# A change to a kernel

A Trainium2 kernel in raw Bass. Each change is traced through the code before it is run; then its result is given, and at the end why.

## The inputs

From the reference program:

~~~python
kernel_name = 'mk_conv_attn_hybrid_d2_conv_nhwc128_8b78d5'
~~~

The reference program's inputs, by name, type and shape:

~~~text
x: float32 [4, 32, 128, 128]
L0_conv_key_w: float32 [1, 16, 16, 9, 2]
L0_conv_key_skip_w: float32 [1, 16]
L0_conv_key_skip_b: float32 [16]
L0_conv_query_w: float32 [1, 16, 16, 9, 2]
L0_conv_query_skip_w: float32 [1, 16]
L0_conv_query_skip_b: float32 [16]
L0_conv_value_w: float32 [1, 16, 16, 9, 2]
L0_conv_value_skip_w: float32 [1, 16]
L0_conv_value_skip_b: float32 [16]
L0_conv_proj_w: float32 [16, 1, 32, 17, 2]
L0_conv_proj_skip_w: float32 [16, 1]
L0_conv_proj_skip_b: float32 [1]
L0_conv_norm1_g: float32 [1]
L0_conv_norm1_b: float32 [1]
L0_conv_attn_norm_g: float32 [1]
L0_conv_attn_norm_b: float32 [1]
L0_conv_norm2_g: float32 [1]
L0_conv_norm2_b: float32 [1]
L0_conv_mixer_w1: float32 [1, 1, 32, 17, 2]
L0_conv_mixer_skip_w1: float32 [1, 1]
L0_conv_mixer_skip_b1: float32 [1]
L0_conv_mixer_norm_g1: float32 [1]
L0_conv_mixer_norm_b1: float32 [1]
L0_conv_mixer_w2: float32 [1, 1, 32, 17, 2]
L0_conv_mixer_skip_w2: float32 [1, 1]
L0_conv_mixer_skip_b2: float32 [1]
L0_conv_mixer_norm_g2: float32 [1]
L0_conv_mixer_norm_b2: float32 [1]
L0_conv_mixer_out_g: float32 [1]
L0_conv_mixer_out_b: float32 [1]
L1_attn_rotation_params: float32 [16384]
L1_attn_entangle_params: float32 [16384]
L1_attn_Wq: float32 [128, 128]
L1_attn_Wk: float32 [128, 128]
L1_attn_Wv: float32 [128, 128]
L1_ffn_router_w: float32 [128, 8]
L1_ffn_router_b: float32 [8]
L1_ffn_expert_w: float32 [8, 128, 128]
L1_ffn_expert_b: float32 [8, 128]
~~~

## The kernel

This version passes the check below. Parts that the changes do not touch are left out, as marked.

~~~python
from contextlib import ExitStack
import numpy as np
# ... lines 3 to 8 stand in the diff
P = 128
NB, NT, NH, NW = 4, 32, 128, 128
NI = NB * NT
HEADS = 16
K33 = 33
FQ = 2 * K33
K17 = 17
FM = 2 * K17
ROWS = 2 * K17
NM = ROWS * K17
# ... lines 19 to 21 left out
GRP = 4
NG = NI // GRP
# ... lines 24 to 26 left out
D = 128
SEQ = NT * NH
KT = SEQ // P
QC = 512
NQC = SEQ // QC
# ... lines 32 to 37 left out
def tables():
# ... lines 39 to 48 left out
    low = np.zeros((ROWS, K17))
# ... lines 50 to 52 left out
    low[0, 0] = 1
# ... lines 54 to 74 left out
class Chain:
    def __init__(self, eng, sem):
        self.eng, self.sem, self.n, self.off = eng, sem, 0, 0
    def step(self, ins):
        ins.then_inc(self.sem, 1)
        self.n += 1
        self.eng.wait_ge(self.sem, self.off + self.n)
    def enter(self, it, per):
        self.before, self.per = self.n, per
# ... lines 84 to 87 left out
        self.off = 0
def reached(eng, sem, value):
    if not (isinstance(value, int) and value <= 0):
        eng.wait_ge(sem, value)
def over(ap, axis, n):
    shape = list(ap.shape)
    return ap.unsqueeze(axis).to_broadcast(shape[:axis] + [n] + shape[axis:])
def semaphores(nc, held, stage, names):
    made = {n: nc.alloc_semaphore(f"{stage}_{n}") for n in names.split()}
    held.extend(made.values())
# ... lines 98 to 105 stand in the diff
    m.keep = keep
    m.ident = keep[:, 0:P]
    m.tie = keep[:, P:].rearrange("p (i j) -> p i j", i=EXPERTS)
    small = sb(ctx, "small", [P, 208])
    m.sc = small[:, 0:len(SCALARS)]
    m.skips = small[:, 32:96]
    m.biases = small[:, 96:144]
    m.col = small[:, 144:176]
    m.gram = small[:, 176:208]
    m.ps = [ctx.enter_context(nc.psum_tensor(f"bank{i}", [P, 512], F32)) for i in range(8)]
    with ExitStack() as l0:
        c0 = where['dft'][0]
        m.tab = sb(l0, "table", [P, where['var'][1] - c0])
        def tab(name, rows=P):
            lo, hi = where[name]
            return m.tab[0:rows, lo - c0:hi - c0]
        m.dft = tab('dft')
        m.dft17 = m.dft.rearrange("p (s k) -> p s k", s=2)[:, :, 0:K17]
        m.rows, m.cols, m.batch, m.low, m.var = tab('rows', FM), tab('cols', FM), tab('batch'), tab('low'), tab('var')
        pair = sb(l0, "pair", [P, 2, 2 * NM])
        m.wraw = pair[0:64, 0, :].rearrange("p (r k c) -> p r k c", r=ROWS, c=2)
        m.weff = pair[0:64, 1, :].rearrange("p (c m) -> p c m", c=2)
        m.feat = pair[:, 0, :].rearrange("p (x y) -> p x y", x=FM)
# ... lines 129 to 140 left out
        m.turned = r[:, :]
# ... lines 142 to 156 left out
    m.mixD = b[:, 2048:2176]
    m.mixT = b[:, 2176:2304]
    m.mixA = b[:, 2304:2432]
    m.score, m.expo, m.prob = (b[:, 10496 + 512 * i:11008 + 512 * i].rearrange("p (h s) -> p h s", h=HEADS)
                               for i in range(3))
    m.dcq = b[0:1, 12804:13316].rearrange("p (h s) -> p h s", h=HEADS)
    m.dck = b[0:1, 13316:15364].rearrange("p (h t) -> p h t", h=HEADS)
    m.wk = b[:, 15364:16384]
    m.zprod = b[:, 0:4096].rearrange("p (s k h t) -> p s k h t", s=2, k=4, h=4)
# ... lines 166 to 181 stand in the diff
        m.lnT = sb(l2, "normed_T", [P, 2, GRP, P])
        m.rw = sb(l2, "router_weights", [P, EXPERTS])
        m.rb = sb(l2, "router_biases", [P, EXPERTS])
        m.eb = sb(l2, "expert_biases", [EXPERTS, D])
        m.gT = sb(l2, "gates_T", [EXPERTS, 2, GRP, P])
        m.pa = sb(l2, "scaled_a", [P, 2, 4, D])
        m.pb = sb(l2, "scaled_b", [P, 2, 4, D])
        m.pc = sb(l2, "scaled_sum", [P, 2, 4, D])
        m.y = sb(l2, "group_result", [P, 2, GRP, D])
# ... lines 191 to 193 left out
        m.fac = sb(l2, "row_factors", [P, 4, NI])
    return m
def stage_tokens(nc, held, m, ins, tok, const):
    s = semaphores(nc, held, "tokens", "tables x weights cleared scalars v sums averaged added rooted stored ready")
    x = ins['x'].rearrange("b t h w -> (b t) h w")
    Q = NH // 4
    nt = m.keep.shape[1]
    with nc.Block() as block:
        @block.sync
        def _(sp):
            for q in range(4):
                sp.dma_start(m.a[:, q * Q:q * Q + Q, :], x[:, q * Q:q * Q + Q, :]).then_inc(s.x, 16)
            sp.wait_ge(s.ready, 1)
            for q in range(4):
                sp.dma_start(tok[:, q * Q:q * Q + Q, :], m.a[:, q * Q:q * Q + Q, :]).then_inc(s.stored, 16)
            sp.wait_ge(s.stored, 64)
        @block.gpsimd
        def _(pool):
            pool.memset(m.wraw, 0.0).then_inc(s.cleared, 1)
            pool.memset(m.mixw, 0.0).then_inc(s.cleared, 1)
            pool.memset(m.turned, 0.0)
        @block.scalar
        def _(act):
# ... lines 217 to 219 left out
            with nc.allow_non_contiguous_dma(reason="skip weights and biases, a few numbers"):
                for i, n in enumerate(SCALARS):
                    src = ins[n]
                    if len(src.shape) == 2:
                        src = src.rearrange("a b -> (a b)")
                    act.dma_start(m.sc[:, i:i + 1], src.partition_broadcast(P)).then_inc(s.scalars, 16)
                for i, n in enumerate(['query', 'key', 'value', 'proj']):
                    w = ins[f'L0_conv_{n}_skip_w'].rearrange("a b -> (a b)")
                    act.dma_start(m.skips[:, 16 * i:16 * i + 16], w.partition_broadcast(P)).then_inc(s.scalars, 16)
                    if n == 'proj':
                        w = ins['L0_conv_proj_w'][:, 0]
                        act.dma_start(m.wraw[48:64, 0:16], w[:, 0:16]).then_inc(s.weights, 16)
                        act.dma_start(m.wraw[48:64, K17 + 1:ROWS], w[:, 31:15:-1]).then_inc(s.weights, 16)
# ... lines 233 to 236 left out
                    act.dma_start(m.wraw[16 * i:16 * i + 16, 0:8, 0:9], w[:, 0:8]).then_inc(s.weights, 16)
                    act.dma_start(m.wraw[16 * i:16 * i + 16, K17 + 1:K17 + 9, 0:9], w[:, 15:7:-1])\
                        .then_inc(s.weights, 16)
                load_mixer(act, m, ins, 1, s.weights)
            act.wait_ge(s.added, 1)
            act.activation(m.spare[:, 320:352], m.spare[:, 320:352], ACT.Sqrt).then_inc(s.rooted, 1)
            act.wait_ge(s.added, 2)
            act.activation(m.col[:, 4:5], m.col[:, 3:4], ACT.Sqrt).then_inc(s.rooted, 1)
            act.wait_ge(s.tables, 32)
            act.wait_ge(s.weights, 16 * 10)
            act.wait_ge(s.scalars, 16 * (len(SCALARS) + 7))
        @block.tensor
        def _(pe):
            pe.wait_ge(s.tables, 32)
            pe.wait_ge(s.sums, 1)
            pe.matmul(m.ps[0][:, 0:32], m.batch, m.spare[:, 192:224], start=True, stop=True).then_inc(s.averaged, 1)
            pe.wait_ge(s.sums, 2)
            pe.matmul(m.ps[1][:, 0:32], m.batch, m.spare[:, 352:384], start=True, stop=True).then_inc(s.averaged, 1)
        @block.vector
        def _(vec):
# ... lines 257 to 260 left out
            sq = m.spare[:, 448:512].rearrange("p (g k) -> p g k", g=32)
# ... lines 262 to 277 left out
            vec.tensor_scalar(rstd, m.ps[1][:, 0:32], EPS, None, ALU.add).then_inc(s.added, 1)
            vec.wait_ge(s.rooted, 1)
# ... lines 280 to 291 left out
            vec.tensor_scalar(m.col[:, 3:4], m.col[:, 3:4], EPS, None, ALU.add).then_inc(s.added, 1)
            vec.wait_ge(s.rooted, 2)
# ... lines 294 to 298 left out
def load_mixer(eng, m, ins, i, sem):
    w = ins[f'L0_conv_mixer_w{i}'][0, 0]
    eng.dma_start(m.mixw[:, 0:16], w[0:16].partition_broadcast(P)).then_inc(sem, 16)
    eng.dma_start(m.mixw[:, K17 + 1:ROWS], w[31:15:-1].partition_broadcast(P)).then_inc(sem, 16)
def stage_forward(nc, held, m, tok):
    s = semaphores(nc, held, "forward", "in0 in1 in2 in3 first copied second scaled v")
# ... lines 305 to 308 left out
    with nc.Block() as block:
        @block.sync
        def _(sp):
            def body(it):
                for u in range(UN):
                    g = it * UN + u
                    reached(sp, s.first, g - UN + 1)
                    sp.dma_start(m.load[:, u], tok_img[:, bass.ds(g * GRP, GRP), :]).then_inc(arrived[u], 16)
            body(0)
            with sp.Fori(1, NG // UN) as it:
                body(it)
# ... lines 320 to 341 left out
        def _(act):
            with act.Fori(0, NG // UN) as it:
                for u in range(UN):
                    g = it * UN + u
                    act.wait_ge(s.first, g + 1)
                    act.copy(m.half33[:, bass.ds(g * GRP, GRP), :],
                             m.ps[u % 2][:, 0:GRP * FQ].rearrange("p (t x) -> p t x", t=GRP)).then_inc(s.copied, 1)
        @block.vector
        def _(vec):
            c = Chain(vec, s.v)
            for r in range(rounds):
                vec.wait_ge(s.second, r + 1)
                vec.tensor_scalar(m.ft[:, r * per:r * per + per, :].rearrange("p x y -> p (x y)"),
                                  m.ps[4 + r % 4][:, 0:per * FQ], m.col[:, 0:1], None, ALU.mult)\
                    .then_inc(s.scaled, 1)
            vec.wait_ge(s.scaled, rounds)
            c.step(vec.tensor_scalar(m.ft[:, 0, 0:1], m.ft[:, 0, 0:1], m.col[:, 1:2], None, ALU.add))
# ... lines 359 to 365 left out
    c.step(vec.scalar_tensor_tensor(out=im[:, 0:K17], in0=sc, scalar=-1.0, in1=cs, op0=ALU.mult, op1=ALU.subtract))
def stage_modes(nc, held, m):
    s = semaphores(nc, held, "modes", "v modes weights high turned copied gram")
    R2 = 2.0 ** 0.5
    wt = m.weff.rearrange("p c (r k) -> p c r k", r=ROWS)
# ... lines 371 to 458 left out
def stage_weights(nc, held, m):
    s = semaphores(nc, held, "weights", "v")
    w = weight_views(m)
    with nc.Block() as block:
        @block.vector
        def _(vec):
# ... lines 465 to 471 left out
            low = over(m.low, 2, HEADS)
# ... lines 473 to 516 left out
def stage_scores(nc, held, m):
    s = semaphores(nc, held, "scores", "v a p0 p1 p2 p3 used done sub exp cleared probs turned copied mixed mixc")
# ... lines 519 to 521 left out
    with nc.Block() as block:
        def operands(k, j):
            a, part = left[j]
# ... lines 525 to 573 left out
        def _(act):
            for k in range(LOWT):
                if k:
                    act.wait_ge(s.used, 4 * (k - 1) + 4)
                a, part = left[3]
# ... lines 579 to 611 left out
def stage_mix(nc, held, m, mix):
# ... lines 613 to 617 left out
    with nc.Block() as block:
# ... lines 619 to 649 left out
        def _(act):
            for k, (m0, n) in enumerate(MT):
                act.wait_ge(s.turned, k + 1)
                src = m.ps[k % 3][:, 0:2 * P].rearrange("p (c n) -> p c n", c=2)[:, :, 0:n]
                act.copy(m.modes[:, :, m0:m0 + n], src).then_inc(s.copied, 1)
            copy_coefficients(act, m, s, len(MT))
        @block.sync
        def _(sp):
            sp.wait_ge(s.added, NCH)
            for q in range(4):
                sp.dma_start(mix[:, 32 * q:32 * q + 32, :], m.a[:, 32 * q:32 * q + 32, :]).then_inc(s.stored, 16)
            sp.wait_ge(s.stored, 64)
        @block.vector
        def _(vec):
# ... lines 664 to 670 left out
            for i, (k, q) in enumerate(steps):
# ... lines 672 to 674 left out
                for j, (part, u) in enumerate([(0, w.ur), (1, w.ui), (0, w.ui), (1, w.ur)]):
                    src = m.ps[2 * (i % 3) + part][0:n, :].rearrange("p (h t) -> p h t", h=4)
                    ins = vec.tensor_tensor(m.zprod[0:n, i % 2, j], src, over(u[0:n, k, 4 * q:4 * q + 4], 2, P), ALU.mult)
# ... lines 678 to 707 left out
    return vec.scalar_tensor_tensor(out=g[:, 0, :, 1], in0=ip, scalar=-1.0, in1=im_, op0=ALU.mult, op1=ALU.subtract)
# ... lines 709 to 734 left out
def banked(m, bank):
    return m.ps[bank][:, :].rearrange("p (t w) -> p t w", t=GRP)
def stage_inverse(nc, held, m, kind, mix=None, ins=None):
# ... lines 738 to 858 left out
    sc1, bi1, sc2, bi2, sa, sb = (m.aff[:, i, :] for i in range(6))
# ... lines 860 to 863 left out
        def _(pe):
            pe.wait_ge(s.ones, 1)
            for i, src in enumerate([total, t]):
                pe.wait_ge(s.sums, i + 1)
                pe.matmul(m.ps[i][:, 0:P], ones, src, start=True, stop=True).then_inc(s.summed, 1)
        @block.scalar
        def _(act):
            for i, (dst, src) in enumerate([(root, var), (root2, t)][:2 if kind == 'proj' else 1]):
                act.wait_ge(s.added, i + 1)
                act.activation(dst, src if i else root, ACT.Sqrt).then_inc(s.rooted, 1)
# ... lines 874 to 906 left out
def stage_attended(nc, held, m):
    s = semaphores(nc, held, "attended", "normed staged first copied")
    with nc.Block() as block:
        @block.vector
        def _(vec):
            def step(t, u):
# ... lines 913 to 919 left out
                if live(g):
                    vec.wait_ge(s.first, g + 1)
                    vec.tensor_copy(m.half17[:, bass.ds(g * GRP, GRP), :],
                                    m.ps[u % 2][:, 0:GRP * FM].rearrange("p (t x) -> p t x", t=GRP))\
                        .then_inc(s.copied, 1)
            sweep(vec, step, 2)
        @block.scalar
        def _(act):
            def step(t, u):
                act.wait_ge(s.normed, t + 1)
                reached(act, s.first, t - 1)
                for j in range(GRP):
                    img = bass.ds(t * GRP + j, 1)
                    e = act.activation(m.ust[:, u % 2, j, :], m.b[:, img, :].rearrange("p a w -> p (a w)"), ACT.Identity,
                                       scale=m.aff[:, 2, img], bias=m.aff[:, 3, img])
                e.then_inc(s.staged, 1)
            sweep(act, step, 0)
        @block.tensor
        def _(pe):
            def step(t, u):
                pe.wait_ge(s.staged, t + 1)
                reached(pe, s.copied, t - 1)
                for j in range(GRP):
                    mm = pe.matmul(m.ps[u % 2][:, j * FM:j * FM + FM], m.ust[:, u % 2, j, :], m.dft17,
                                   start=True, stop=True)
                mm.then_inc(s.first, 1)
            sweep(pe, step, 0)
def stage_mixer(nc, held, m, i):
    s = semaphores(nc, held, f"mixer{i}", "v second added rooted coef turned copied")
# ... lines 949 to 953 left out
    var, root, fac, con = (m.col[:, 16 + j:17 + j] for j in range(4))
    with nc.Block() as block:
        @block.tensor
        def _(pe):
            for r, (lo, hi) in enumerate(rounds):
                for xf in range(lo, hi):
                    mm = pe.matmul(m.ps[r][:, (xf - lo) * FM:(xf - lo) * FM + FM], m.half17[:, :, xf], m.dft17,
                                   start=True, stop=True)
                mm.then_inc(s.second, 1)
            turn_coefficients(pe, m, s, 0)
        @block.scalar
        def _(act):
            act.wait_ge(s.added, 1)
            act.activation(root, var, ACT.Sqrt).then_inc(s.rooted, 1)
            copy_coefficients(act, m, s, 0)
        @block.vector
        def _(vec):
# ... lines 971 to 989 left out
            vec.tensor_scalar(var, var, EPS, None, ALU.add).then_inc(s.added, 1)
            vec.wait_ge(s.rooted, 1)
# ... lines 992 to 996 left out
def stage_residual(nc, held, m, ins):
    s = semaphores(nc, held, "residual", "in0 in1 in2 in3 normed partly whole")
# ... lines 999 to 1001 left out
    with nc.Block() as block:
        @block.sync
        def _(sp):
            def body(it):
                for u in range(UN):
                    g = it * UN + u
                    reached(sp, s.whole, g - UN + 1)
                    sp.dma_start(load[:, u], x_img[:, bass.ds(g * GRP, GRP), :]).then_inc(arrived[u], 16)
# ... lines 1010 to 1013 left out
        def _(act):
            def step(t, u):
                for j in range(GRP):
                    img = bass.ds(t * GRP + j, 1)
                    a = m.a[:, img, :].rearrange("p a w -> p (a w)")
                    e = act.activation(a, a, ACT.Identity, scale=m.aff[:, 0, img], bias=m.aff[:, 1, img])
                e.then_inc(s.normed, 1)
            sweep(act, step, 0)
        @block.gpsimd
        def _(pool):
            def body(it):
                for u in range(UN):
                    g = it * UN + u
                    pool.wait_ge(arrived[u], (it + 1) * 16)
                    pool.tensor_tensor(group(m.b, g), group(m.b, g), load[:, u], ALU.add).then_inc(s.partly, 1)
            with pool.Fori(0, NG // UN) as it:
                body(it)
        @block.vector
        def _(vec):
            def step(t, u):
                if live(t):
                    reached(vec, s.whole, t)
                    vec.wait_ge(s.normed, t + 1)
# ... lines 1037 to 1039 left out
                if live(g):
                    if isinstance(g, int) and g == NG - 1:
                        vec.wait_ge(s.whole, NG)
                    for j in range(GRP):
                        img = bass.ds(g * GRP + j, 1)
                        vec.bn_stats(m.stat[:, img, :], m.b[:, img, :])
            sweep(vec, step, 1)
def row_factors(vec, c, st, fac, factor, rooted):
    mean, dev, t, q = (fac[:, i, :] for i in range(4))
    vec.tensor_tensor(t, st[:, :, 1], st[:, :, 4], ALU.add)
    c.step(vec.tensor_tensor(dev, st[:, :, 1], st[:, :, 4], ALU.subtract))
    vec.tensor_scalar(mean, t, 0.5, None, ALU.mult)
    c.step(vec.tensor_scalar(dev, dev, 0.5, None, ALU.mult))
    c.step(vec.tensor_tensor(dev, dev, dev, ALU.mult))
    c.step(vec.tensor_tensor(q, st[:, :, 2], st[:, :, 5], ALU.add))
    c.step(vec.scalar_tensor_tensor(out=dev, in0=q, scalar=1.0 / D, in1=dev, op0=ALU.mult, op1=ALU.add))
    vec.tensor_scalar(dev, dev, EPS, None, ALU.add).then_inc(factor, 1)
# ... lines 1057 to 1068 stand in the diff
            for i, n in enumerate(names):
                src = ins[n]
                if len(src.shape) == 1:
                    src = src.rearrange("(d e) -> d e", d=D)
                sp.dma_start(raw[:, i, :], src).then_inc(s.loaded, 16)
# ... lines 1074 to 1079 stand in the diff
            pe.wait_ge(s.mapsc, 1)
            for i in (0, 1):
                mm = pe.matmul(m.ps[6][:, i * D:i * D + D], rawT[:, i, :], rawT[:, 2 + i, :], start=True, stop=True)
            mm.then_inc(s.maps, 1)
            def step(t, u):
                pe.wait_ge(s.staged, t + 1)
                reached(pe, s.copied, t - 1)
                for j in range(GRP):
                    mm = pe.transpose(m.ps[u % 2][:, j * P:j * P + P], ln[:, u % 2, j, :], m.ident)
                mm.then_inc(s.turnedr, 1)
            sweep(pe, step, 0)
        @block.scalar
        def _(act):
            act.wait_ge(s.factor, 1)
            act.activation(fac[:, 1], fac[:, 1], ACT.Sqrt).then_inc(s.rooted, 1)
            def step(t, u):
                act.wait_ge(s.turnedr, t + 1)
                act.copy(group(m.a, t), banked(m, u % 2)).then_inc(s.copied, 1)
            sweep(act, step, 0)
        @block.vector
        def _(vec):
            c = Chain(vec, s.v)
# ... lines 1102 to 1107 stand in the diff
            vec.wait_ge(s.maps, 1)
            vec.wait_ge(s.mapsc, 1)
            vec.tensor_copy(m.maps[:, 0:2, :].rearrange("p k d -> p (k d)"), m.ps[6][:, 0:2 * D])
            vec.tensor_copy(m.maps[:, 2, :], rawT[:, 4, :])
            def step(t, u):
                reached(vec, s.turnedr, t - 1)
                for j in range(GRP):
                    img = t * GRP + j
                    e = vec.tensor_scalar(ln[:, u % 2, j, :], m.b[:, bass.ds(img, 1), :], fac[:, 0, bass.ds(img, 1)],
                                          fac[:, 1, bass.ds(img, 1)], ALU.subtract, ALU.mult)
                e.then_inc(s.staged, 1)
# ... lines 1119 to 1266 stand in the diff
    out_img = out.rearrange("b t h w -> h (b t) w")
    ONE = 1
    stored = [s.stored0, s.stored1]
    with nc.Block() as block:
        @block.sync
        def _(sp):
            with nc.allow_non_contiguous_dma(reason="weights of the experts, once"):
                sp.dma_start(m.w8[:, :].rearrange("p (e c) -> p e c", e=EXPERTS),
                             ins['L1_ffn_expert_w'].rearrange("e d c -> d e c")).then_inc(s.loaded, 16)
                sp.dma_start(m.rw[:, :], ins['L1_ffn_router_w']).then_inc(s.loaded, 16)
                sp.dma_start(m.rb[:, :], ins['L1_ffn_router_b'].partition_broadcast(P)).then_inc(s.loaded, 16)
                sp.dma_start(m.eb[:, :], ins['L1_ffn_expert_b']).then_inc(s.loaded, 16)
            with sp.Fori(0, NG // 2) as it:
                for u in (0, 1):
                    g = it * 2 + u
                    sp.wait_ge(s.result, g + 1)
                    sp.dma_start(out_img[:, bass.ds(g * GRP, GRP), :], m.y[:, u]).then_inc(stored[u], 16)
# ... lines 1284 to 1286 left out
        def _(pe):
            pe.wait_ge(s.loaded, 64)
            def experts(g, u, tiles):
                for j in tiles:
# ... lines 1291 to 1296 left out
                    mm.then_inc(s.tiles, 1)
            def step(t, u):
                if live(t):
                    pe.wait_ge(s.normed, t + 1)
# ... lines 1301 to 1303 left out
                    mm.then_inc(s.turned, 1)
# ... lines 1305 to 1312 left out
                if live(t):
                    pe.wait_ge(s.copied, t + 1)
# ... lines 1315 to 1329 left out
        def _(act):
            act.wait_ge(s.factor, 1)
            act.activation(m.fac[:, 1], m.fac[:, 1], ACT.Sqrt).then_inc(s.rooted, 1)
            def scale(g, u, tiles):
                for j in tiles:
                    n = g * GRP + j
                    act.wait_ge(s.tiles, n + 1)
# ... lines 1337 to 1341 left out
            def step(t, u):
                if live(t):
                    act.wait_ge(s.turned, t + 1)
                    reached(act, s.tiles, (t - 1) * GRP)
                    act.copy(m.lnT[:, u % 2], banked(m, 0)).then_inc(s.copied, 1)
# ... lines 1347 to 1349 left out
                if live(t):
                    act.wait_ge(s.shifted, t + 1)
                    act.activation(m.gt[:, u % 2, 1], m.gt[:, u % 2, 1], ACT.Exp).then_inc(s.exp, 1)
# ... lines 1353 to 1360 left out
        def _(pool):
            with pool.Fori(0, NI // 2) as it:
                for u in (0, 1):
                    n = it * 2 + u
                    pool.wait_ge(s.scaled_a, n + 1)
                    pool.wait_ge(s.scaled_b, n + 1)
                    pool.wait_ge(s.reduced, ONE + it * 2)
                    pool.tensor_tensor(m.pc[:, u], m.pa[:, u], m.pb[:, u], ALU.add).then_inc(s.scaled_sum, 1)
        @block.vector
        def _(vec):
            c = Chain(vec, s.v)
            vec.sem_inc(s.reduced, ONE)
            vec.wait_ge(s.loaded, 64)
            row_factors(vec, c, m.st, m.fac, s.factor, s.rooted)
            def normed(t, u):
# ... lines 1376 to 1380 left out
                e.then_inc(s.normed, 1)
            def weigh(g, u, tiles, before):
                for j in tiles:
                    n = g * GRP + j
                    vec.wait_ge(s.tiles, n + 1)
                    reached(vec, s.scaled_sum, n - 1)
                    src = m.ps[4 + 2 * (j % 2)][:, :].rearrange("p (e c) -> p e c", e=4)
# ... lines 1388 to 1449 left out
        held = []
# ... lines 1451 to 1482 left out
def kernel(**inputs):
# ... lines 1484 to 1487 left out
    for name in NAMES:
        a = np.ascontiguousarray(inputs[name])
        arrays[f"in_{name}"] = a
        ins[name] = nc.dram_tensor(f"in_{name}", a.shape, mybir.dt.from_np(a.dtype), kind="ExternalInput").ap()
# ... lines 1492 to 1498 left out
~~~

## The check

Each version is built for the chip and then run in the instruction-level simulator with its race detector on. The run must end, and the outputs must be finite and agree with the reference within bounds. A version can fail by a data race, a semaphore race, a deadlock, NaN or inf, wrong values, a read of memory that it has not written, or a refusal by the build. The simulator fills memory that was never written with NaN and refuses most reads of bytes that still belong to an earlier tile.

## Change 1, to the kernel above

~~~diff
--- before.py
+++ after.py
@@ -3,6 +3,8 @@
 import concourse.bass as bass
 from concourse import mybir
 F32 = mybir.dt.float32
+F32R = mybir.dt.float32r
+F16 = mybir.dt.float16
 ALU = mybir.AluOpType
 ACT = mybir.ActivationFunctionType
 AX = mybir.AxisListType
@@ -98,8 +100,8 @@
     return Names(made)
 def memory(nc, ctx, where):
     m = Views()
-    def sb(scope, name, shape):
-        return scope.enter_context(nc.sbuf_tensor(name, shape, F32))
+    def sb(scope, name, shape, dtype=F32):
+        return scope.enter_context(nc.sbuf_tensor(name, shape, dtype))
     m.a = sb(ctx, "images_a", [P, NI, NW])
     m.b = sb(ctx, "images_b", [P, NI, NW])
     keep = sb(ctx, "keep", [P, where['tie'][1]])
@@ -166,16 +168,23 @@
     m.zsum = b[:, 4096:8192].rearrange("p (c h t) -> p c h t", c=2, h=HEADS)
     m.st = sb(ctx, "row_stats", [P, NI, 6])
     with ExitStack() as l1:
-        m.kT = sb(l1, "keys_T", [P, SEQ])
-        m.qT = sb(l1, "queries_T", [P, SEQ])
-        m.q2 = sb(l1, "query_norms", [P, SEQ])
-        m.v = sb(l1, "values", [P, KT, D + 1])
+        m.scratch = sb(l1, "normed_scratch", [P, 3072])
+    with ExitStack() as l1:
+        m.kH = sb(l1, "keys_high", [P, SEQ], F32R)
+        m.kL = sb(l1, "keys_low", [P, SEQ], F32R)
+        m.v = sb(l1, "values", [P, KT, 2 * D + 2], F16)
+        m.qH = sb(l1, "queries_high", [P, 2, QC], F32R)
+        m.qL = sb(l1, "queries_low", [P, 2, QC], F32R)
+        m.q2 = sb(l1, "query_norms", [P, 2, QC])
         m.dist = sb(l1, "distances", [P, 2, QC])
-        m.prb = sb(l1, "weights", [P, 2, QC])
+        m.wt = sb(l1, "weights", [P, 2, QC])
+        m.wH = sb(l1, "weights_high", [P, 2, QC], F16)
+        m.wL = sb(l1, "weights_low", [P, 2, QC], F16)
         m.maps = sb(l1, "maps", [P, 3, D])
+        m.unit = sb(l1, "value_units", [P, D])
+        m.halves = sb(l1, "halves", [P, P])
         m.k2 = sb(l1, "key_norms", [P, KT])
         m.rden = sb(l1, "reciprocals", [P, 8])
-        m.halves = sb(l1, "halves", [P, P])
     with ExitStack() as l2:
         m.ln = sb(l2, "normed", [P, 2, GRP, D])
         m.w8 = sb(l2, "expert_weights", [P, EXPERTS * D])
@@ -1057,12 +1066,13 @@
     vec.wait_ge(rooted, 1)
     c.step(vec.reciprocal(dev, dev))
 def stage_normed(nc, held, m, ins):
-    s = semaphores(nc, held, "normed", "v loaded turned mapsc maps done rooted factor staged turnedr copied")
+    s = semaphores(nc, held, "normed", "v loaded turned mapsc maps done rooted factor staged turnedr copied scaled units")
     names = ['L1_attn_rotation_params', 'L1_attn_entangle_params', 'L1_attn_Wq', 'L1_attn_Wk', 'L1_attn_Wv']
-    raw = m.kT[:, 0:640].rearrange("p (k d) -> p k d", k=5)
-    rawT = m.kT[:, 640:1280].rearrange("p (k d) -> p k d", k=5)
-    fac = m.kT[:, 1280:1280 + 4 * NI].rearrange("p (k t) -> p k t", k=4)
-    ln = m.qT[:, 0:1024].rearrange("p (s t w) -> p s t w", s=2, t=GRP)
+    raw = m.scratch[:, 0:640].rearrange("p (k d) -> p k d", k=5)
+    rawT = m.scratch[:, 640:1280].rearrange("p (k d) -> p k d", k=5)
+    fac = m.scratch[:, 1280:1280 + 4 * NI].rearrange("p (k t) -> p k t", k=4)
+    ln = m.scratch[:, 1792:2816].rearrange("p (s t w) -> p s t w", s=2, t=GRP)
+    diag, unit = m.scratch[:, 2816:2944], m.scratch[:, 2944:2948]
     with nc.Block() as block:
         @block.sync
         def _(sp):
@@ -1074,6 +1084,8 @@
         @block.tensor
         def _(pe):
             pe.wait_ge(s.loaded, 80)
+            pe.wait_ge(s.scaled, 1)
+            pe.matmul(m.ps[7][:, 0:D], m.halves[:, :], diag, start=True, stop=True).then_inc(s.units, 1)
             for i in range(5):
                 mm = pe.transpose(m.ps[4 + i // 4][:, (i % 4) * D:(i % 4) * D + D], raw[:, i, :], m.ident)
             mm.then_inc(s.turned, 1)
@@ -1102,6 +1114,17 @@
             row_factors(vec, c, m.stat, fac, s.factor, s.rooted)
             vec.memset(m.halves[:, :], 0.5)
             vec.memset(m.v[:, :, D:D + 1], 1.0)
+            vec.wait_ge(s.loaded, 80)
+            vec.tensor_reduce(unit[:, 0:1], raw[:, 4, :], AX.X, ALU.max)
+            c.step(vec.tensor_reduce(unit[:, 1:2], raw[:, 4, :], AX.X, ALU.min))
+            c.step(vec.scalar_tensor_tensor(out=unit[:, 2:3], in0=unit[:, 1:2], scalar=-1.0, in1=unit[:, 0:1],
+                                            op0=ALU.mult, op1=ALU.max))
+            c.step(vec.tensor_scalar(unit[:, 2:3], unit[:, 2:3], 1e-30, None, ALU.max))
+            c.step(vec.reciprocal(unit[:, 3:4], unit[:, 2:3]))
+            vec.tensor_scalar(diag, m.ident, unit[:, 2:3], None, ALU.mult)
+            vec.tensor_scalar(raw[:, 4, :], raw[:, 4, :], unit[:, 3:4], None, ALU.mult).then_inc(s.scaled, 1)
+            vec.wait_ge(s.units, 1)
+            vec.tensor_scalar(m.unit[:, :], m.ps[7][:, 0:D], 2.0, None, ALU.mult)
             vec.wait_ge(s.turned, 1)
             vec.tensor_copy(rawT[:, 0:4, :].rearrange("p k d -> p (k d)"), m.ps[4][:, :])
             vec.tensor_copy(rawT[:, 4, :], m.ps[5][:, 0:D]).then_inc(s.mapsc, 1)
@@ -1119,148 +1142,257 @@
             sweep(vec, step, 0)
 LEAD = 3
 def stage_attention(nc, held, m):
-    s = semaphores(nc, held, "attn", "proj_k proj_q proj_v k_copied k_squared q_copied q_squared v_copied q_norm k_norm "
-                   "q_norm_copied k_norm_copied turned v_stored scores dist inner outer summed recip added")
+    s = semaphores(nc, held, "attn", "proj_k proj_v k_high k_low k_squared k_norm k_norm_copied v_copied turned v_high "
+                   "v_low proj_q q_high q_low q_squared q_norm q_norm_copied scores dist inner outer high low "
+                   "summed_high summed_low recip moved merged scaled added")
     a = m.a[:, :, :].rearrange("p a b -> p (a b)")
-    vst, sq = m.dist[:, 0, :], m.prb
     NC = SEQ // 512
-    ONE = 1
+    START = 2
     TILES = NQC * KT
     with nc.Block() as block:
         @block.tensor
         def _(pe):
-            for sem in (s.k_norm, s.q_norm, s.turned, s.summed):
-                pe.sem_inc(sem, ONE)
+            for sem in (s.summed_high, s.summed_low):
+                pe.sem_inc(sem, START)
+            def project_queries(c, finished):
+                pe.wait_ge(s.added, START + finished)
+                pe.wait_ge(s.q_norm_copied, START + c)
+                pe.matmul(m.ps[3][:, :], m.maps[:, 0, :], a[:, bass.ds(c * QC, QC)], start=True, stop=True)\
+                    .then_inc(s.proj_q, 1)
+            def query_norms(c, slot):
+                pe.wait_ge(s.q_squared, c + 1)
+                pe.wait_ge(s.q_low, c + 1)
+                pe.matmul(m.ps[3][:, :], m.halves[:, :], m.q2[:, slot, :], start=True, stop=True).then_inc(s.q_norm, 1)
+            def norm_and_turn(b, ch):
+                n = b * NC + ch
+                pe.wait_ge(s.k_squared, n + 1)
+                for j in range(4):
+                    mm = pe.matmul(m.ps[6][:, ch * 4 + j:ch * 4 + j + 1], m.wt[:, ch % 2, j * P:j * P + P],
+                                   m.halves[:, 0:1], start=True, stop=True)
+                mm.then_inc(s.k_norm, 1)
+                if ch >= 2:
+                    pe.wait_ge(s.v_low, n - 1)
+                pe.wait_ge(s.v_copied, n + 1)
+                for j in range(4):
+                    mm = pe.transpose(m.ps[7 if ch % 2 else 2][:, j * P:j * P + P], m.dist[:, ch % 2, j * P:j * P + P],
+                                      m.ident)
+                mm.then_inc(s.turned, 1)
             with pe.Fori(0, NB) as b:
-                pe.wait_ge(s.dist, ONE + b * TILES)
-                pe.wait_ge(s.added, ONE + b * (NQC * 4))
+                pe.wait_ge(s.dist, START + b * TILES)
+                pe.wait_ge(s.merged, START + b * (NQC * 4))
+                project_queries(b * NQC, b * NQC)
                 for ch in range(NC):
                     n = b * NC + ch
                     src = a[:, bass.ds(n * 512, 512)]
-                    pe.wait_ge(s.k_copied, ONE + n)
-                    pe.matmul(m.ps[0][:, :], m.maps[:, 1, :], src, start=True, stop=True).then_inc(s.proj_k, 1)
-                    pe.wait_ge(s.q_copied, ONE + n)
-                    pe.wait_ge(s.q_squared, ONE + n)
-                    pe.matmul(m.ps[1][:, :], m.maps[:, 0, :], src, start=True, stop=True).then_inc(s.proj_q, 1)
-                    pe.wait_ge(s.v_copied, ONE + n)
-                    pe.matmul(m.ps[2][:, :], m.maps[:, 2, :], src, start=True, stop=True).then_inc(s.proj_v, 1)
-                    pe.wait_ge(s.q_norm_copied, ONE + n)
-                    pe.wait_ge(s.q_squared, ONE + n + 1)
-                    pe.matmul(m.ps[3][:, :], m.halves[:, :], sq[:, 1, :], start=True, stop=True).then_inc(s.q_norm, 1)
-                    pe.wait_ge(s.k_norm_copied, ONE + n)
-                    pe.wait_ge(s.k_squared, ONE + n + 1)
-                    for j in range(4):
-                        mm = pe.matmul(m.ps[4][:, j:j + 1], sq[:, 0, j * P:j * P + P], m.halves[:, 0:1],
-                                       start=True, stop=True)
-                    mm.then_inc(s.k_norm, 1)
-                    pe.wait_ge(s.v_stored, ONE + n)
-                    pe.wait_ge(s.v_copied, ONE + n + 1)
-                    for j in range(4):
-                        mm = pe.transpose(m.ps[5][:, j * P:j * P + P], vst[:, j * P:j * P + P], m.ident)
-                    mm.then_inc(s.turned, 1)
-                for sem in (s.k_copied, s.q_copied, s.q_squared, s.v_stored, s.q_norm_copied, s.k_norm_copied):
-                    pe.wait_ge(sem, ONE + (b + 1) * NC)
-                def run(qc, first, last):
-                    n0 = (b * NQC + qc) * KT
+                    if ch >= 2:
+                        pe.wait_ge(s.k_low, n - 1)
+                        pe.wait_ge(s.k_squared, n - 1)
+                    pe.matmul(m.ps[ch % 2][:, :], m.maps[:, 1, :], src, start=True, stop=True).then_inc(s.proj_k, 1)
+                    if ch >= 2:
+                        pe.wait_ge(s.v_copied, n - 1)
+                    pe.matmul(m.ps[4 + ch % 2][:, :], m.maps[:, 2, :], src, start=True, stop=True).then_inc(s.proj_v, 1)
+                    if ch == 0:
+                        query_norms(b * NQC, 0)
+                    else:
+                        norm_and_turn(b, ch - 1)
+                norm_and_turn(b, NC - 1)
+                for sem in (s.k_low, s.k_squared, s.v_low, s.v_copied):
+                    pe.wait_ge(sem, (b + 1) * NC)
+                pe.wait_ge(s.k_norm_copied, b + 1)
+                def run(qc, slot, first, last):
+                    c = b * NQC + qc
+                    n0 = c * KT
                     def scores(k):
-                        if not first or k >= 4:
-                            pe.wait_ge(s.dist, ONE + n0 + k - 3)
-                        q = bass.ds((qc + k // KT) * QC, QC)
-                        pe.matmul(m.ps[k % 4][:, :], m.kT[:, k % KT * P:k % KT * P + P], m.qT[:, q],
-                                  start=True, stop=True).then_inc(s.scores, 1)
+                        tile, q = k % KT, (slot + k // KT) % 2
+                        if k == KT:
+                            pe.wait_ge(s.q_low, c + 2)
+                        if not first or k >= LEAD:
+                            pe.wait_ge(s.dist, START + n0 + k + 1 - (2 if tile < 2 else 3))
+                        for i, (key, query) in enumerate(((m.kH, m.qH), (m.kL, m.qH), (m.kH, m.qL))):
+                            mm = pe.matmul(m.ps[tile % 3][:, :], key[:, tile * P:tile * P + P], query[:, q, :],
+                                           start=(i == 0), stop=(i == 2))
+                        mm.then_inc(s.scores, 1)
+                    def sum_low(k):
+                        pe.wait_ge(s.low, START + n0 + k + 1)
+                        for j in range(4):
+                            mm = pe.matmul(m.ps[4 + j][:, 0:D + 1], m.wL[:, k % 2, j * P:j * P + P],
+                                           m.v[:, k, 0:D + 1], start=False, stop=(k == KT - 1))
+                        mm.then_inc(s.summed_low, 1)
                     if first:
                         for k in range(LEAD):
                             scores(k)
                     for k in range(KT):
                         if k + LEAD < (KT if last else KT + LEAD):
                             scores(k + LEAD)
-                        pe.wait_ge(s.outer, ONE + n0 + k + 1)
-                        if k == 0 and not first:
-                            pe.wait_ge(s.added, ONE + (b * NQC + qc) * 4)
+                        if k == 8 and not last:
+                            project_queries(c + 1, c)
+                        if k == 16 and not last:
+                            query_norms(c + 1, 1 - slot)
+                        pe.wait_ge(s.high, START + n0 + k + 1)
                         for j in range(4):
-                            mm = pe.matmul(m.ps[4 + j][:, 0:D + 1], m.prb[:, k % 2, j * P:j * P + P], m.v[:, k, :],
-                                           start=(k == 0), stop=(k == KT - 1))
-                        mm.then_inc(s.summed, 1)
-                run(0, True, False)
-                with pe.Fori(1, NQC - 1) as qc:
-                    run(qc, False, False)
-                run(NQC - 1, False, True)
+                            if k == 0 and not first:
+                                pe.wait_ge(s.merged, START + (c - 1) * 4 + j + 1)
+                            mm = pe.matmul(m.ps[4 + j][:, 0:2 * D + 1], m.wH[:, k % 2, j * P:j * P + P],
+                                           m.v[:, k, 0:2 * D + 1], start=(k == 0), stop=False)
+                        mm.then_inc(s.summed_high, 1)
+                        if k > 0:
+                            sum_low(k - 1)
+                    sum_low(KT - 1)
+                run(0, 0, True, False)
+                with pe.Fori(0, NQC // 2 - 1) as pair:
+                    for i in (1, 2):
+                        run(pair * 2 + i, i % 2, False, False)
+                run(NQC - 1, 1, False, True)
         @block.vector
         def _(vec):
-            for sem in (s.q_copied, s.q_norm_copied, s.k_norm_copied, s.v_stored, s.dist, s.added):
-                vec.sem_inc(sem, ONE)
+            for sem in (s.q_norm_copied, s.dist, s.high, s.merged, s.added):
+                vec.sem_inc(sem, START)
+            def split_queries(c, slot):
+                vec.wait_ge(s.proj_q, c + 1)
+                vec.tensor_copy(m.qH[:, slot, :], m.ps[3][:, :]).then_inc(s.q_high, 1)
+                vec.wait_ge(s.q_high, c + 1)
+                vec.tensor_tensor(m.qL[:, slot, :], m.ps[3][:, :], m.qH[:, slot, :], ALU.subtract).then_inc(s.q_low, 1)
             with vec.Fori(0, NB) as b:
-                for ch in range(NC):
+                split_queries(b * NQC, 0)
+                for ch in range(NC + 1):
                     n = b * NC + ch
-                    vec.wait_ge(s.proj_q, n + 1)
-                    vec.tensor_copy(m.qT[:, ch * 512:ch * 512 + 512], m.ps[1][:, :]).then_inc(s.q_copied, 1)
-                    vec.wait_ge(s.q_norm, ONE + n + 1)
-                    vec.tensor_copy(m.q2[:, ch * 512:ch * 512 + 512], m.ps[3][:, :]).then_inc(s.q_norm_copied, 1)
-                    vec.wait_ge(s.k_norm, ONE + n + 1)
-                    vec.tensor_copy(m.k2[:, 4 * ch:4 * ch + 4], m.ps[4][:, 0:4]).then_inc(s.k_norm_copied, 1)
-                    vec.wait_ge(s.turned, ONE + n + 1)
-                    vec.tensor_copy(m.v[:, 4 * ch:4 * ch + 4, 0:D], m.ps[5][:, :].rearrange("p (j d) -> p j d", j=4))\
-                        .then_inc(s.v_stored, 1)
-                vec.wait_ge(s.q_norm_copied, ONE + (b + 1) * NC)
-                vec.wait_ge(s.k_norm_copied, ONE + (b + 1) * NC)
-                def distances(qc, k, first):
-                    n0 = (b * NQC + qc) * KT
-                    vec.wait_ge(s.scores, n0 + k + 1)
-                    vec.wait_ge(s.outer, ONE + (n0 + k - 1 if k >= 2 or not first else n0))
-                    vec.scalar_tensor_tensor(out=m.dist[:, k % 2, :], in0=m.ps[k % 4][:, :], scalar=m.k2[:, k:k + 1],
-                                             in1=m.q2[:, bass.ds(qc * QC, QC)], op0=ALU.subtract,
-                                             op1=ALU.subtract).then_inc(s.dist, 1)
+                    part = slice(ch * 512, ch * 512 + 512)
+                    if ch < NC:
+                        vec.wait_ge(s.proj_k, n + 1)
+                        vec.tensor_copy(m.kH[:, part], m.ps[ch % 2][:, :]).then_inc(s.k_high, 1)
+                    if ch > 0:
+                        tiles = slice(4 * ch - 4, 4 * ch)
+                        vec.wait_ge(s.v_high, n)
+                        vec.tensor_tensor(m.v[:, tiles, D + 1:2 * D + 1],
+                                          m.ps[2 if ch % 2 else 7][:, :].rearrange("p (j d) -> p j d", j=4),
+                                          m.v[:, tiles, 0:D], ALU.subtract).then_inc(s.v_low, 1)
+                    if ch < NC:
+                        vec.wait_ge(s.k_high, n + 1)
+                        vec.tensor_tensor(m.kL[:, part], m.ps[ch % 2][:, :], m.kH[:, part], ALU.subtract)\
+                            .then_inc(s.k_low, 1)
+                vec.wait_ge(s.k_norm, (b + 1) * NC)
+                vec.tensor_copy(m.k2[:, :], m.ps[6][:, 0:KT]).then_inc(s.k_norm_copied, 1)
+                vec.wait_ge(s.k_norm_copied, b + 1)
+                def distances(qc, slot, k):
+                    c = b * NQC + qc + k // KT
+                    t, slot = (b * NQC + qc) * KT + k, (slot + k // KT) % 2
+                    if k % KT == 0:
+                        vec.wait_ge(s.q_norm_copied, START + c + 1)
+                    vec.wait_ge(s.scores, t + 1)
+                    vec.wait_ge(s.outer, START + t - 1)
+                    vec.scalar_tensor_tensor(out=m.dist[:, k % 2, :], in0=m.ps[k % KT % 3][:, :],
+                                             scalar=m.k2[:, k % KT:k % KT + 1], in1=m.q2[:, slot, :],
+                                             op0=ALU.subtract, op1=ALU.subtract).then_inc(s.dist, 1)
+                def high_part(qc, k):
+                    t = (b * NQC + qc) * KT + k
+                    vec.wait_ge(s.outer, START + t + 1)
+                    vec.wait_ge(s.summed_high, START + t - 1)
+                    vec.wait_ge(s.low, START + t - 1)
+                    vec.tensor_copy(m.wH[:, k % 2, :], m.wt[:, k % 2, :]).then_inc(s.high, 1)
                 def finish(qc):
                     c = b * NQC + qc
-                    rows = [bass.ds(b * KT + qc * 4 + j, 1) for j in range(4)]
-                    vec.wait_ge(s.summed, ONE + c * KT + KT)
+                    def low(j):
+                        return a[:, bass.ds(c * QC + j * D, D)]
+                    vec.wait_ge(s.summed_high, START + (c + 1) * KT)
+                    vec.wait_ge(s.summed_low, START + (c + 1) * KT)
                     for j in range(4):
-                        e = vec.reciprocal(m.rden[:, j:j + 1], m.ps[4 + j][:, D:D + 1])
-                    e.then_inc(s.recip, 1)
-                    vec.wait_ge(s.recip, c + 1)
+                        vec.reciprocal(m.rden[:, j:j + 1], m.ps[4 + j][:, D:D + 1])
+                        e = vec.tensor_copy(low(j), m.ps[4 + j][:, D + 1:2 * D + 1])
+                        e.then_inc(s.moved, 1)
                     for j in range(4):
-                        x = m.b[:, rows[j], :].rearrange("p a d -> p (a d)")
-                        vec.scalar_tensor_tensor(out=x, in0=m.ps[4 + j][:, 0:D], scalar=m.rden[:, j:j + 1], in1=x,
-                                                 op0=ALU.mult, op1=ALU.add).then_inc(s.added, 1)
-                    vec.wait_ge(s.added, ONE + c * 4 + 4)
+                        part = m.ps[3][:, j * D:j * D + D]
+                        vec.wait_ge(s.moved, c * 4 + j + 1)
+                        vec.tensor_tensor(part, m.ps[4 + j][:, 0:D], low(j), ALU.add).then_inc(s.merged, 1)
+                    for j in range(4):
+                        part = m.ps[3][:, j * D:j * D + D]
+                        vec.wait_ge(s.merged, START + c * 4 + j + 1)
+                        e = vec.scalar_tensor_tensor(out=part, in0=part, scalar=m.rden[:, j:j + 1], in1=m.unit[:, :],
+                                                     op0=ALU.mult, op1=ALU.mult)
+                    e.then_inc(s.scaled, 1)
+                    vec.wait_ge(s.scaled, c + 1)
+                    x = m.b[:, bass.ds(c * 4, 4), :]
+                    vec.tensor_tensor(x, banked(m, 3), x, ALU.add).then_inc(s.added, 1)
+                    vec.wait_ge(s.added, START + c + 1)
                     vec.tensor_copy(m.rden[:, 4:8], m.rden[:, 0:4])
                     for j in range(4):
-                        vec.bn_stats(m.st[:, rows[j], :], m.b[:, rows[j], :])
-                def run(qc, first):
+                        row = bass.ds(c * 4 + j, 1)
+                        vec.bn_stats(m.st[:, row, :], m.b[:, row, :])
+                def run(qc, slot, first, last):
                     for k in range(KT):
-                        distances(qc, k, first)
-                        if k == 1 and not first:
+                        if k + 1 < KT or not last:
+                            distances(qc, slot, k + 1)
+                        high_part(qc, k)
+                        if k == 0 and not first:
                             finish(qc - 1)
-                run(0, True)
-                with vec.Fori(1, NQC) as qc:
-                    run(qc, False)
+                        if k == 10 and not last:
+                            split_queries(b * NQC + qc + 1, 1 - slot)
+                distances(0, 0, 0)
+                run(0, 0, True, False)
+                with vec.Fori(0, NQC // 2 - 1) as pair:
+                    for i in (1, 2):
+                        run(pair * 2 + i, i % 2, False, False)
+                run(NQC - 1, 1, False, True)
                 finish(NQC - 1)
         @block.scalar
         def _(act):
-            for sem in (s.k_copied, s.k_squared, s.q_squared, s.v_copied, s.outer):
-                act.sem_inc(sem, ONE)
+            act.sem_inc(s.outer, START)
+            def square_queries(c, slot):
+                act.wait_ge(s.proj_q, c + 1)
+                act.wait_ge(s.q_low, c + 1)
+                act.activation(m.q2[:, slot, :], m.ps[3][:, :], ACT.Square).then_inc(s.q_squared, 1)
+            def copy_norms(c, slot):
+                act.wait_ge(s.q_norm, c + 1)
+                act.copy(m.q2[:, slot, :], m.ps[3][:, :]).then_inc(s.q_norm_copied, 1)
             with act.Fori(0, NB) as b:
-                for ch in range(NC):
+                act.wait_ge(s.low, START + b * TILES)
+                act.wait_ge(s.summed_high, START + b * TILES)
+                act.wait_ge(s.summed_low, START + b * TILES)
+                square_queries(b * NQC, 0)
+                for ch in range(NC + 1):
                     n = b * NC + ch
-                    act.wait_ge(s.proj_k, n + 1)
-                    act.wait_ge(s.k_norm, ONE + n)
-                    act.activation(sq[:, 0, :], m.ps[0][:, :], ACT.Square).then_inc(s.k_squared, 1)
-                    act.copy(m.kT[:, ch * 512:ch * 512 + 512], m.ps[0][:, :]).then_inc(s.k_copied, 1)
-                    act.wait_ge(s.q_copied, ONE + n + 1)
-                    act.wait_ge(s.q_norm, ONE + n)
-                    act.activation(sq[:, 1, :], m.ps[1][:, :], ACT.Square).then_inc(s.q_squared, 1)
-                    act.wait_ge(s.proj_v, n + 1)
-                    act.wait_ge(s.turned, ONE + n)
-                    act.copy(vst, m.ps[2][:, :]).then_inc(s.v_copied, 1)
-                act.wait_ge(s.k_norm, ONE + (b + 1) * NC)
-                with act.Fori(0, NQC) as qc:
+                    if ch < NC:
+                        act.wait_ge(s.proj_v, n + 1)
+                        if ch >= 2:
+                            act.wait_ge(s.turned, n - 1)
+                        act.copy(m.dist[:, ch % 2, :], m.ps[4 + ch % 2][:, :]).then_inc(s.v_copied, 1)
+                    if ch == 0:
+                        copy_norms(b * NQC, 0)
+                    else:
+                        act.wait_ge(s.turned, n)
+                        act.copy(m.v[:, 4 * ch - 4:4 * ch, 0:D],
+                                 m.ps[2 if ch % 2 else 7][:, :].rearrange("p (j d) -> p j d", j=4)).then_inc(s.v_high, 1)
+                    if ch < NC:
+                        act.wait_ge(s.k_low, n + 1)
+                        if ch >= 2:
+                            act.wait_ge(s.k_norm, n - 1)
+                        act.activation(m.wt[:, ch % 2, :], m.ps[ch % 2][:, :], ACT.Square).then_inc(s.k_squared, 1)
+                act.wait_ge(s.k_norm, (b + 1) * NC)
+                def run(qc, slot, last):
                     n0 = (b * NQC + qc) * KT
                     for k in range(KT):
-                        act.wait_ge(s.dist, ONE + n0 + k + 1)
+                        act.wait_ge(s.dist, START + n0 + k + 1)
                         act.activation(m.dist[:, k % 2, :], m.dist[:, k % 2, :], ACT.Exp, scale=2.0).then_inc(s.inner, 1)
+                        act.wait_ge(s.low, START + n0 + k - 1)
                         act.wait_ge(s.inner, n0 + k + 1)
-                        act.wait_ge(s.summed, ONE + (n0 + k - 1 if k >= 2 else n0))
-                        act.activation(m.prb[:, k % 2, :], m.dist[:, k % 2, :], ACT.Exp).then_inc(s.outer, 1)
+                        act.activation(m.wt[:, k % 2, :], m.dist[:, k % 2, :], ACT.Exp).then_inc(s.outer, 1)
+                        if k == 10 and not last:
+                            square_queries(b * NQC + qc + 1, 1 - slot)
+                        if k == 18 and not last:
+                            copy_norms(b * NQC + qc + 1, 1 - slot)
+                run(0, 0, False)
+                with act.Fori(0, NQC // 2 - 1) as pair:
+                    for i in (1, 2):
+                        run(pair * 2 + i, i % 2, False)
+                run(NQC - 1, 1, True)
+        @block.gpsimd
+        def _(pool):
+            pool.sem_inc(s.low, START)
+            with pool.Fori(0, NB * NQC) as c:
+                for k in range(KT):
+                    pool.wait_ge(s.high, START + c * KT + k + 1)
+                    pool.wait_ge(s.summed_low, START + c * KT + k - 1)
+                    pool.tensor_tensor(m.wL[:, k % 2, :], m.wt[:, k % 2, :], m.wH[:, k % 2, :], ALU.subtract)\
+                        .then_inc(s.low, 1)
 def stage_experts(nc, held, m, ins, out):
     s = semaphores(nc, held, "experts", "loaded v factor rooted normed turned copied logits shifted exp gates gates_turned "
                    "gates_copied biased tiles scaled_a scaled_b scaled_sum reduced partly result stored0 stored1")
~~~

### Trace

1. Hunks, in order.
- `F32R`, `F16` are added; `sb` takes a dtype.
- `memory`: `scratch` [P,3072] gets its own scope; new are `kH`, `kL`, `qH`, `qL` (F32R), `v` [P,32,258], `wH`, `wL` (F16), `wt`, `unit`; `q2` has two slots.
- `stage_normed`: views move to `scratch`; semaphores `scaled`, `units`.
- TensorE: `halves` × `diag` into bank 7.
- VectorE: row maxima of Wv, `diag`, scaling of `raw[:, 4, :]`, `m.unit`.
- `stage_attention`: rewritten; `START = 2`, banks 0 to 7, a GpSimd block, `m.a` as spill.

2. Space. The old scope held 76,064 bytes. The new one holds 32,768 + 16,512 + 20,480 + 4,096 + 2,560 + 160 = 76,576, which is 512 more. The size of `keep` is left out, so no total can be formed. Semaphores grow by 9 + 2; their release is left out.

3. First writers. `scratch` (12,288 bytes) lies under `kH` (16,384), so `maps`, `halves`, `unit` and `v` stay clear of it. Its views end at column 2948. All eight chunks of `kH` and `kL` are written before `pe.wait_ge(sem, (b + 1) * NC)` passes. In `v`, ScalarE writes 0:128, the memset writes 128, VectorE writes 129:257. Column 257 is unwritten, and reads stop at `0:2 * D + 1`.

4. `stage_normed`. Each reduction result is read after a `c.step`. `s.scaled` sits on the last VectorE write, after `halves` and `diag`, and TensorE waits for it before the bank 7 matmul and the transposes. VectorE reads bank 7 after `s.units` while TensorE writes banks 4 and 5. Row d of `raw[:, 4, :]` becomes output feature d through `maps[:, 2, :]` as stationary operand. `unit[p, d]` = 2 × 0.5 × max_d restores that scale.

5. Projection phase, b=0. Does a bank have two users at once?
- Banks 0/1: VectorE copies `kH`, waits `k_high`, writes `kL`; ScalarE squares after `k_low` n+1. At ch=2 TensorE waits `k_low`≥1 and `k_squared`≥1.
- Banks 4/5: ch=2 waits `v_copied`≥1; ScalarE refills `dist[0]` after `turned`≥1.
- Transposes: chunk 0 goes to bank 2; readers at ch=1 take `2 if ch % 2`, which is bank 2. Chunk 7 goes to bank 7, read at ch=8. VectorE reads after `v_high`; chunk 2 overwrites bank 2 after `v_low`≥1.
- Bank 6: 32 single-column matmuls with `start=True`. The Trainium skill (PSUM — Partial Sum Buffer) says the first-matmul flag clears bits and leaves data, so all 32 columns survive.
- Progress: `square_queries` precedes ScalarE's loop, so `query_norms(0)` is fed; `norm_and_turn(0, 0)` needs `k_squared`≥1, given in ScalarE's ch=0. No cycle forms.

6. Batch boundary, b=1. TensorE waits `dist`≥258, `merged`≥34, `added`≥10, `q_norm_copied`≥10: 256 tiles, 32 merges, 8 finishes, 8 copies, each plus 2. ScalarE waits `low`, `summed_high`, `summed_low`≥258 before touching `dist`, `wt`, `v`. VectorE rewrites `kH` after its wait on the last `scores`.

7. Score banks `tile % 3`. At k=5 bank 2 last held tile 2; the wait is `dist` ≥ 2+n0+3, which counts tile 2. Is the wrap safe, since 32 is no multiple of 3? k=32 uses bank 0, last tile 30, wait n0+31. k=33 uses bank 1, last tile 31, wait n0+32. Both count the right tile. The reader uses `k % KT % 3`, the same bank.
Does the tighter wait block? At TensorE's k=30, `distances(31)` follows `high_part(29)`, which needs `summed_high` and `low` through tile 27. `low` of tile 27 needs `summed_low` through tile 25. TensorE has issued both, so it proceeds.

8. Double slots, tile t.
- `dist[t%2]`: written after `outer` ≥ 2+t−1, which counts tile t−2.
- `wt`: written after `low` of t−2, itself behind `high` of t−2.
- `wH`: written after `summed_high` and `low` of t−2.
- `wL`: written after `summed_low` of t−2.
At t=0 the thresholds are 1, met by the opening increment of 2. Each semaphore has one incrementing engine. `act.wait_ge(s.k_norm, (b + 1) * NC)` frees `wt` from the squares.

9. Bank 3 in run c. `project_queries(c + 1, c)` waits `added` ≥ 2+c, so `finish(c−1)` has left the bank. The split follows `proj_q`, the square follows `q_low`, the norm matmul follows both, the copy follows `q_norm`. Can `finish(c)` write while ScalarE still copies? `distances(qc, slot, 32)` earlier waited `q_norm_copied` ≥ 2+c+2, which counts that copy. For `finish(7)` the last user is `finish(6)`, closed by its wait on `added`. Slots `qH[1 - slot]`, `q2[1 - slot]` were last read in chunk c−1, behind `scores` and `dist` waits.

10. Accumulators, banks 4 to 7. The k=0 high matmul starts columns 0:257; low matmuls add onto 0:129. `sum_low(31)` is issued before the next start, and the PSUM page says matmuls complete in program order. That start waits `merged` ≥ 2+(c−1)·4+j+1, the last read of bank 4+j. `finish(c−1)` follows `high_part(0)` and needs only sums already issued. The matmul with the stop flag writes 0:129 alone; the same page gives that flag no observable effect on hardware. `rden[j]` is read after `moved` and `merged`. The spill `low(j)` overwrites chunk c of `a`, whose projections VectorE has already awaited.

11. Operands and values. Each VectorE instruction has at most one PSUM input, and VectorE's PSUM writes are fp32. GpSimd touches SBUF only. F16 offsets are 2-byte aligned. Matmul pairs share a dtype, with N at most 512. The weights exp(exp(2·dist)) lie near [1, e], and the scaled values are sums of 128 bounded terms, both within F16. The dropped products, low × low, are second order. On F32R as a VectorE operand and on mixed dtypes in GpSimd's `tensor_tensor`, the Trainium skill does not say, so those remain open.

12. Weighing. No printed line leaves an unordered access, a cycle or an unwritten read. The riskiest new access is `finish` writing bank 3, closed by `vec.wait_ge(s.q_norm_copied, START + c + 1)`; next is the bank wrap, closed by `(2 if tile < 2 else 3)`. The remaining doubt is a build refusal over the new dtypes, space or semaphores. The version is expected to pass.

Verdict before the run: it passes the check (chance of passing: 66 in 100).

### Result

The version passed the check.

## Why change 1 passed

A near version failed with a data race:

~~~text
PsumBankConflict: PSUM bank conflict (core 0): Activation READ(bank0) and the earlier DVE READ(bank0) both use PSUM bank 0, partitions 0-31, and nothing orders them: the earlier instruction is DVE instruction #1390 and engine Activation is only synchronized with DVE instructions through #1389.
Prior Instruction I-8730 : DVE TensorCopy wait:S[attn_proj_k]>=R[DVE_tmp_8723] out=[dt.float32r@keys_high_set:[[4096, 128], [1, 512]]] in=[dt.float32@bank0_set:[[512, 128], [1, 512]]]  update:S[attn_k_high]++1
[cut]
~~~

From that version to this one:

~~~diff
--- before.py
+++ after.py
@@ -1234,5 +1234,5 @@
                                 pe.wait_ge(s.merged, START + (c - 1) * 4 + j + 1)
                             mm = pe.matmul(m.ps[4 + j][:, 0:2 * D + 1], m.wH[:, k % 2, j * P:j * P + P],
-                                           m.v[:, k, 0:2 * D + 1], start=(k == 0), stop=(k == KT - 1))
+                                           m.v[:, k, 0:2 * D + 1], start=(k == 0), stop=False)
                         mm.then_inc(s.summed_high, 1)
                         if k > 0:
@@ -1352,8 +1352,4 @@
                     n = b * NC + ch
                     if ch < NC:
-                        act.wait_ge(s.proj_k, n + 1)
-                        if ch >= 2:
-                            act.wait_ge(s.k_norm, n - 1)
-                        act.activation(m.wt[:, ch % 2, :], m.ps[ch % 2][:, :], ACT.Square).then_inc(s.k_squared, 1)
                         act.wait_ge(s.proj_v, n + 1)
                         if ch >= 2:
@@ -1366,4 +1362,9 @@
                         act.copy(m.v[:, 4 * ch - 4:4 * ch, 0:D],
                                  m.ps[2 if ch % 2 else 7][:, :].rearrange("p (j d) -> p j d", j=4)).then_inc(s.v_high, 1)
+                    if ch < NC:
+                        act.wait_ge(s.k_low, n + 1)
+                        if ch >= 2:
+                            act.wait_ge(s.k_norm, n - 1)
+                        act.activation(m.wt[:, ch % 2, :], m.ps[ch % 2][:, :], ACT.Square).then_inc(s.k_squared, 1)
                 act.wait_ge(s.k_norm, (b + 1) * NC)
                 def run(qc, slot, last):
~~~

The rule, from the Trainium skill (PSUM — Partial Sum Buffer) and applied by the message: two engines may not use one bank and quadrant at once, reads against reads included.

The weak place is banks 0/1. Before the change ScalarE alone read the key projection. Now VectorE reads `m.ps[ch % 2]` twice, for `kH` and `kL`, and ScalarE reads it for the Square.

In the near version the Square waited on `act.wait_ge(s.proj_k, n + 1)`, the same event that releases VectorE's copy. At ch=0 both became free at `proj_k` = 1. The message names that copy: I-8730, TensorCopy waiting on `attn_proj_k`, bank0 into `keys_high`. The Activation read is not printed; the Square of `m.ps[ch % 2]` into `m.wt` is ScalarE's only read of bank 0 in this stage.

This version has `act.wait_ge(s.k_low, n + 1)`. `k_low` is raised by the subtraction, which follows `vec.wait_ge(s.k_high, n + 1)`, so both VectorE reads are complete. TensorE refills the bank at ch=2 after `k_low` ≥ 1 and `k_squared` ≥ 1. The same pattern guards bank 3 (`q_low`) and banks 2/7 (`v_high`).

By that page the near version's overlap would raise a collision error and give wrong reads on a chip (not run). The pass shows simulator behaviour, not chip behaviour.

The trace in hindsight. The forecast was right. Step 5 decided it: "ScalarE squares after `k_low` n+1". Step 12 ranked bank 3 riskiest; the near version broke at bank 0.

Step 8 is false in "Each semaphore has one incrementing engine": `q_norm_copied` gets its opening 2 from VectorE and later increments from ScalarE. These are ordered, since ScalarE's first follows `proj_q`, which waits for that 2.

Step 3 guessed that `scratch` lies under `kH`; step 2 lacked the size of `keep`. The result settles space, semaphore count, F32R operands on VectorE and GpSimd's mixed dtypes for the build and simulator; on a chip, not run.

To carry over. When a change gives a PSUM bank a second reading engine, check that one reader waits for the other's last read of that bank; both waiting on the matmul's semaphore leaves them unordered.
